# A change to a kernel

A Trainium2 kernel in raw Bass. Each change is traced through the code before it is run; then its result is given, and at the end why.

## The inputs

From the reference program:

~~~python
kernel_name = 'mk_adaln_attn_ffn_d1_seqx_r4_3b4c06'
~~~

The reference program's inputs, by name, type and shape:

~~~text
x: float32 [32, 64, 1024]
itok_B_0_2: int32 [32]
itok_B_0_7: int32 [32]
L0_cond_W: float32 [1024, 1024]
L0_cond_lora_A: float32 [5, 1024, 32]
L0_cond_lora_B_w: float32 [1024, 32]
L0_attn_w_qkv: float32 [1536, 1024]
L0_attn_b_qkv: float32 [1536]
L0_attn_w_o: float32 [1024, 1024]
L0_attn_b_o: float32 [1024]
L0_cond2_W: float32 [1024, 1024]
L0_cond2_Wr: float32 [8, 1024]
L0_cond2_A: float32 [8, 16, 1024]
L0_cond2_B: float32 [8, 1024, 16]
L0_ffn_W_base: float32 [1024, 1024]
L0_ffn_b_base: float32 [1024]
L0_ffn_W_router: float32 [8, 1024]
L0_ffn_A: float32 [8, 16, 1024]
L0_ffn_B: float32 [8, 1024, 16]
~~~

## The kernel

This version passes the check below. Parts that the changes do not touch are left out, as marked.

~~~python
import numpy as np
import concourse.bass as bass
from concourse import mybir
from collections import namedtuple
from contextlib import ExitStack
F32 = mybir.dt.float32
F32R = mybir.dt.float32r
BF16 = mybir.dt.bfloat16
I32 = mybir.dt.int32
ALU = mybir.AluOpType
ACT = mybir.ActivationFunctionType
AX = mybir.AxisListType
P = 128
BATCH, SEQ, D = 32, 64, 1024
TOK = BATCH * SEQ
UNITS = TOK // P
BPU = P // SEQ
KT = D // P
HEADS, KVH, HD = 32, 8, 32
GRP = HEADS // KVH
# ... lines 21 to 23 left out
BANK = 512
NCH = QKV // BANK
# ... lines 26 to 28 left out
GATED = EXP + ERS
FOUT = D + GATED
FCOLS = FOUT + GATED
FCH = 256
# ... lines 33 to 36 left out
HALF = KT // 2
def need(engine, semaphore, value):
    if isinstance(value, int) and value <= 0:
        return
    engine.wait_ge(semaphore, value)
Programs = namedtuple("Programs", "sync scalar gpsimd vector tensor")
def build(nc, a):
    with ExitStack() as ctx:
        names = {}
        def sem(name):
            if name not in names:
                names[name] = ctx.enter_context(nc.semaphore(name))
            return names[name]
        a = dict(a, attn=nc.dram_tensor("attn_scratch", (UNITS, P, KT * P), F32, kind="Internal").ap())
        psum = ctx.enter_context(nc.psum_tensor("psum", [P, 8, BANK], F32))
        with ExitStack() as shared:
            _, lb1_h = (shared.enter_context(nc.sbuf_tensor(n, shape, dt)) for n, shape, dt in (
                ("slots_0_1", [P, 2, D], F32), ("lb_h", [P, KT, P], F32R)))
        ring = ctx.enter_context(nc.sbuf_tensor("ring", [P, 4, D], F32))
        with ExitStack() as shared:
            _, x1, x1_out, a_raw, index = (shared.enter_context(nc.sbuf_tensor(n, shape, dt)) for n, shape, dt in (
                ("x_place", [P, 2, D], F32), ("x1", [P, D], F32), ("x1_out", [P, D], F32),
                ("a_raw", [P, BPU, KT, LR], F32), ("index", [1, BATCH], I32)))
        with ExitStack() as shared:
            _, wo_raw = (shared.enter_context(nc.sbuf_tensor(n, shape, F32)) for n, shape in (
                ("c_h_place", [P, 4, D]), ("wo_raw", [P, 2, D])))
        c = ctx.enter_context(nc.sbuf_tensor("c_high_low", [P, 2, 2, KT, FCH], F32R))
        c_h, c_l = c[:, 0, :, :, :], c[:, 1, :, :, :]
        with ExitStack() as second:
            fold2 = fold_ffn(nc, a, sem, second, psum, ring, c, wo_raw)
            forward, begin_forward, first_weights = feed_forward(nc, a, sem, second, psum, ring, c_h, c_l, wo_raw, x1, x1_out, fold2)
# ... lines 68 to 74 stand in the diff
            def _(sp):
                for stage in (folding1, attend, folding2, forward):
                    stage.sync(sp)
            @block.scalar
            def _(act):
                for stage in (folding1, attend, folding2, forward):
                    stage.scalar(act)
            @block.gpsimd
            def _(pool):
                for stage in (folding1, attend, folding2, forward):
                    stage.gpsimd(pool)
            @block.vector
            def _(dve):
                for stage in (folding1, attend, folding2, forward):
                    stage.vector(dve)
            @block.tensor
            def _(pe):
                for stage in (folding1, attend, folding2, forward):
                    stage.tensor(pe)
def halves(c, b):
    flat = c[:, b, :, :].rearrange("p k c -> p (k c)")
    return flat[:, 0:D], flat[:, D:2 * D]
def by_tile(flat):
    return flat.rearrange("p (k t) -> p k t", k=KT)
class Fold:
# ... lines 100 to 102 left out
    FIRST = 4
    def __init__(self, sem, tag, psum, ring, c, odd, w_dram, c_dram, lb_dram, last_width,
                 w_raw, w_h, w_l, lb_h, lb_l, out_h, out_l, lora_h, lora_l, sums=None):
        self.psum, self.ring, self.c, self.c_h, self.c_l, self.odd = psum, ring, c, c[:, 0, :, :, :], c[:, 1, :, :, :], odd
        self.w_dram, self.c_dram, self.lb_dram, self.last_width = w_dram, c_dram, lb_dram, last_width
        self.w_raw, self.w_h, self.w_l, self.lb_h, self.lb_l = w_raw, w_h, w_l, lb_h, lb_l
        self.out_h, self.out_l, self.lora_h, self.lora_l = out_h, out_l, lora_h, lora_l
        self.chunks = c_dram.shape[0]
        self.sums = sums
        if sums is not None:
# ... lines 113 to 118 left out
        self.w_loaded = [sem(f"{tag}_w_loaded{k}") for k in range(KT)]
        self.w_high, self.w_low = sem(f"{tag}_w_high"), sem(f"{tag}_w_low")
        self.chunk_loaded = [sem(f"{tag}_chunk_loaded{h}") for h in range(2)]
        self.chunk_high, self.chunk_low = sem(f"{tag}_chunk_high"), sem(f"{tag}_chunk_low")
# ... lines 123 to 134 left out
    def buffer(self, e):
        return (e + self.odd) % 2
    def half(self, h):
        return slice(h * HALF, (h + 1) * HALF)
    def raw_chunk(self, h):
        return self.ring[:, h, :].rearrange("p (k c) -> p k c", k=HALF)
    def first_ps(self, i):
        return self.psum[:, i % self.FIRST, i // self.FIRST * FCH:(i // self.FIRST + 1) * FCH] if i < KT else self.psum[:, self.FIRST, 0:FCH]
# ... lines 143 to 146 left out
    def load_chunk(self, sp, ch, h):
        sp.dma_start(self.raw_chunk(h), self.c_dram[bass.ds(ch, 1), :, self.half(h), :].rearrange("o p k c -> (o p) k c")).then_inc(self.chunk_loaded[h], 16)
    def load_next_chunk(self, sp, ch):
        for h in range(2):
            sp.wait_ge(self.chunk_low, 2 * ch - 1 + h)
            self.load_chunk(sp, ch, h)
    def load_w(self, sp, k):
        sp.dma_start(self.w_raw[k], self.w_dram[:, k, :]).then_inc(self.w_loaded[k], 16)
    def load_lora(self, sp):
        sp.dma_start(self.lb_raw, self.lb_dram).then_inc(self.lb_loaded, 16)
    def high_half(self, act, ch, e, h):
        act.wait_ge(self.chunk_loaded[h], 16 * (ch + 1))
        act.activation(self.c_h[:, self.buffer(e), self.half(h), :], self.raw_chunk(h), ACT.Copy).then_inc(self.chunk_high, 1)
# ... lines 160 to 162 left out
    def high_w(self, act, k):
        act.wait_ge(self.w_loaded[k], 16)
        act.activation(self.w_h[:, k, :], self.w_raw[k], ACT.Copy).then_inc(self.w_high, 1)
    def high_lora(self, act):
        act.wait_ge(self.lb_loaded, 16)
        act.wait_ge(self.w_low, KT)
# ... lines 169 to 171 left out
    def high_out(self, act, i, j, e, width, src):
        dst = self.out_h(i, j, e, width) if i < KT else self.lora_h(j, e, width)
        act.activation(dst, src, ACT.Copy).then_inc(self.out_high, 1)
    def copy_side(self, act, ch, e, i, width):
# ... lines 176 to 178 left out
        act.activation(self.sums[:, i % self.GROUP, 0:width], self.tile_ps(e, i, 2 * width)[:, width:2 * width], ACT.Copy).then_inc(self.copied, 1)
    def high_first(self, act):
        for i in range(self.TILES):
            act.wait_ge(self.done, i + 1 + (self.FIRST if i < self.FIRST else 0))
            if self.FIRST <= i < KT:
                act.wait_ge(self.out_low, i - self.FIRST + 1)
# ... lines 185 to 205 left out
    def low_half(self, dve, ch, e, h):
        dve.wait_ge(self.chunk_high, 2 * ch + h + 1)
        high = self.c_h[:, self.buffer(e), self.half(h), :]
        dve.tensor_tensor(self.c_l[:, self.buffer(e), self.half(h), :], self.raw_chunk(h), high.bitcast(F32), ALU.subtract).then_inc(self.chunk_low, 1)
# ... lines 210 to 212 left out
    def low_lora(self, dve):
        dve.wait_ge(self.lb_high, 1)
        high = self.lb_h[:, :, 0:self.lr].bitcast(F32)
        if self.narrow:
            dve.tensor_copy(self.lb_l[:, :, 0:self.high_cols], self.lb_h[:, :, 0:self.high_cols].bitcast(F32))
            dve.memset(self.lb_l[:, :, self.high_cols:P].bitcast(F32), 0.0)
            low = self.lb_h[:, :, self.high_cols:P]
        else:
            low = self.lb_l[:, :, :]
        dve.tensor_tensor(low, self.lb_raw, high, ALU.subtract).then_inc(self.lb_low, 1)
    def low_out(self, dve, i, j, e, width, src):
        pairs = [(self.out_l(i, j, e, width), self.out_h(i, j, e, width), src)] if i < KT else self.lora_l(j, e, width, src)
        for lo, hi, part in pairs:
# ... lines 226 to 249 left out
    def low_w(self, dve, k):
        dve.wait_ge(self.w_high, k + 1)
        dve.tensor_tensor(self.w_l[:, k, :], self.w_raw[k], self.w_h[:, k, :].bitcast(F32), ALU.subtract).then_inc(self.w_low, 1)
    def products(self, pe, out, i, k, e, width, start, only=None, beside=False):
        cols = slice(i * P, (i + 1) * P)
        sh, sl = (self.w_h[:, k, cols], self.w_l[:, k, cols]) if i < KT else (self.lb_h[:, k, :], self.lb_l[:, k, :])
        ch, cl = (c[:, self.buffer(e), k, 0:width] for c in (self.c_h, self.c_l))
        if beside:
            both = self.c[:, :, self.buffer(e), k, 0:width]
            passes = ((sh, both, out), (sl, ch, out[:, 0:width]))
        elif i == KT and self.narrow:
            passes = ((sh, ch, out), (sl, cl, out))
        else:
            passes = ((sh, ch, out), (sh, cl, out), (sl, ch, out))
        for n in range(len(passes)) if only is None else (only,):
            stationary, moving, to = passes[n]
            mm = pe.matmul(to, stationary, moving, start=start and n == 0, stop=k == KT - 1 and n == len(passes) - 1, skip_group_check=True)
        if k == KT - 1 and n == len(passes) - 1:
            mm.then_inc(self.done, 1)
        return mm
    def first(self, pe, k):
        if k % HALF == 0:
            pe.wait_ge(self.chunk_low, k // HALF + 1)
        for n in range(3):
            if n == 0:
                pe.wait_ge(self.w_high, k + 1)
            elif n == 2:
                pe.wait_ge(self.w_low, k + 1)
            for i in range(KT):
                self.products(pe, self.first_ps(i), i, k, 0, FCH, k == 0 and i < self.FIRST, n)
    def first_lora(self, pe):
        pe.wait_ge(self.lb_low, 1)
        for k in range(KT):
            self.products(pe, self.first_ps(KT), KT, k, 0, FCH, k == 0)
    def later(self, pe):
        def step(j, e, width, last):
            ch = 2 * j + e
            for g in range(0, self.TILES, self.GROUP):
                for k in range(KT):
                    if g == 0 and k % HALF == 0:
                        pe.wait_ge(self.chunk_low, 2 * ch + k // HALF + 1)
                    for i in range(g, g + self.GROUP):
                        if k == 0 and not (isinstance(ch, int) and ch == 1 and g == 0):
                            pe.wait_ge(self.out_low, ch * self.TILES + i + 1 - 2 * self.GROUP)
                        beside = last and self.sums is not None
                        mm = self.products(pe, self.tile_ps(e, i, 2 * width if beside else width), i, k, e, width, k == 0, beside=beside)
                    if last and g + self.GROUP == self.TILES and k < KT - 1:
                        mm.then_inc(self.w_free, 1)
        self.later_chunks(pe, step)
def fold_qkv(nc, a, sem, keep, psum, ring, c, lb_h):
    def sb(name, shape, dt=F32R, stack=keep):
        return stack.enter_context(nc.sbuf_tensor(name, shape, dt))
    with nc.sbuf_tensor("w_raw", [P, KT, D], F32) as raw:
        w_raw = [raw[:, k, :] for k in range(KT)]
    chunks = QKV // FCH
    p1_h, p1_l = sb("p1_h", [P, chunks - 1, KT, FCH]), sb("p1_l", [P, chunks - 1, KT, FCH])
    end_h, end_l = sb("end_h", [P, KT, FCH + BPU * LR]), sb("end_l", [P, KT, FCH + BPU * LR])
    pb = sb("pb", [P, QKV])
    with ExitStack() as st:
        w_h, w_l = sb("w_h", [P, KT, D], stack=st), sb("w_l", [P, KT, D], stack=st)
        lb_l = sb("lb_l", [P, KT, P], stack=st)
    def part(p1, end):
        def columns(i, j, e, w):
            if isinstance(j, int) and 2 * j + e == chunks - 1:
                return end[:, i, 0:w]
            return p1[:, bass.ds(2 * j + e, 1), i, :].rearrange("p o c -> p (o c)")
        return columns
    def up(j, e, w):
        return pb[:, bass.ds((2 * j + e) * FCH, w)]
    def low_rows(j, e, w, src):
        r = slice(LR, 2 * LR)
        out = up(j, e, w)[r]
        return [(out, out, src[r])]
    fold = Fold(sem, "f1", psum, ring, c, 0, a["w_cond"], a["wqkv_t"], a["lora_b"], FCH,
# ... lines 324 to 343 stand in the diff
        fold.high_first(act)
        fold.high_later(act, begin_next)
# ... lines 346 to 361 stand in the diff
    return Programs(sync, scalar, gpsimd, vector, tensor)
def load_unit(sp, sem, a, ring, u, half):
    cols = slice(half * HALF * P, (half + 1) * HALF * P)
    sp.dma_start(ring[:, 3, cols], a["x_t"][bass.ds(u, 1), :, half * HALF:(half + 1) * HALF, :]
                 .rearrange("o p k t -> (o p) (k t)")).then_inc(sem(f"x_in{half}"), 16)
def attention(nc, a, sem, keep, psum, ring, c_h, c_l, a_raw, index, fold1, fold2):
    def sb(name, shape, dt=F32):
        return keep.enter_context(nc.sbuf_tensor(name, shape, dt))
    w_h, w_l, pb = fold1.weights_h, fold1.weights_l, fold1.pb
    x_raw = by_tile(ring[:, 3, :])
    x_h, x_l = (by_tile(part) for part in halves(c_h, 0))
    a_h, a_l = (w[1][:, :, FCH:FCH + BPU * LR] for w in (w_h, w_l))
    low4 = sb("low4", [P, 4, LR])
    lows = sb("lows", [P, P], F32R)
    qkv = sb("qkv", [P, QKV])
    b_bc = sb("b_bc", [P, QKV])
# ... lines 378 to 393 left out
    mask_r = sb("mask_r", [P, BANK], BF16)
    mask_f = prob[:, 0, :, :, :].rearrange("p g c k -> p (g c k)")
    out = [psum[:, n, :].rearrange("p (o c) -> p o c", o=2) for n in range(2)] + [psum[:, 2, 0:FCH], psum[:, 3, 0:FCH]]
    down_ps = psum[:, 3, FCH:FCH + BPU * LR]
# ... lines 398 to 412 left out
        sem(n) for n in ("s_done", "s_max", "s_sub", "s_exp", "s_sum", "s_inv", "s_norm"))
# ... lines 414 to 436 left out
    def sync(sp):
# ... lines 438 to 446 left out
        def step(u, main, score, value, nxt):
# ... lines 448 to 451 left out
            if score and not value:
                sp.wait_ge(fold2.chunk_low, 2)
                for k in range(fold2.early):
                    fold2.load_w(sp, k)
            if score and not main:
                sp.wait_ge(half_done, 2 * UNITS)
                for k in range(fold2.early, KT):
                    fold2.load_w(sp, k)
                sp.wait_ge(x_low, 2 * UNITS)
                fold2.load_lora(sp)
                sp.wait_ge(fold2.w_low, fold2.early)
# ... lines 463 to 468 left out
        sp.wait_ge(fold1.lb_low, 1)
        for half in range(2):
            load_unit(sp, sem, a, ring, 0, half)
        sp.wait_ge(fold1.done, fold1.TILES * (fold1.chunks - 1))
# ... lines 473 to 475 left out
        sp.wait_ge(fold1.done, fold1.TILES * fold1.chunks)
# ... lines 477 to 481 left out
        sp.wait_ge(stored, 16 * UNITS)
    def high_x(act, u, half):
        act.wait_ge(x_in[half], 16 * (u + 1))
        need(act, half_done, 2 * u + half - 1)
        act.activation(x_h[:, ks(half), :], x_raw[:, ks(half), :], ACT.Copy).then_inc(x_high, 1)
    def high_a(act, u):
        act.wait_ge(a_in, 32 * (u + 1))
        need(act, low_done, u)
        act.activation(a_h[:, :, :].rearrange("p k (b r) -> p b k r", b=BPU), a_raw[:, :, :, :], ACT.Copy).then_inc(a_high, 1)
# ... lines 491 to 494 left out
    def scalar(act):
        def queries(v, turn, at, n0, n1):
            return act.activation(q_h[:, :, n0:n1, :].rearrange("p b n t -> p n b t"), q_ps(turn, at, n1 - n0), ACT.Copy)
        def values_out(w, b):
# ... lines 499 to 501 left out
            act.activation(attn[:, :, b, :], s_ps[:, b, :].rearrange("p (k t) -> p k t", k=KT), ACT.Copy).then_inc(pv_out, 1)
        def probs_high(w, b):
            act.wait_ge(pt_done, 2 * w + b + 1)
            act.activation(pt_h[:, :, :, :, :].rearrange("p q j g t -> p q (j g t)"), t_ps[:, :, :], ACT.Copy).then_inc(pt_high, 1)
# ... lines 506 to 514 left out
        def step(u, main, score, value, nxt):
# ... lines 516 to 518 left out
            if score:
                act.wait_ge(qkv_out, v + 1)
                act.activation(v_hl[:, 0, :, :, :, :].rearrange("p q j h d -> p (q j h d)"), qkv[:, QK:QKV], ACT.Copy).then_inc(v_high, 1)
# ... lines 522 to 535 left out
            if score:
                act.wait_ge(qk_t, 3 * v + 1)
                need(act, k_low, v)
                act.activation(keys[:, :], t_ps[:, 0, 0:QUADS * P], ACT.Copy).then_inc(k_out, 1)
# ... lines 540 to 543 left out
                for c in range(4):
                    act.activation(k_h[:, :, :, c, :].rearrange("p q b t -> p (q b) t"), k_tiles(), ACT.Copy, scale=hmask[:, c:c + 1]).then_inc(k_high, 1)
# ... lines 546 to 566 left out
            if main:
# ... lines 568 to 573 left out
                act.activation(lows[:, :], low_ps, ACT.Copy).then_inc(low_high, 1)
# ... lines 575 to 577 left out
            elif main:
                act.wait_ge(half_done, 2 * UNITS)
# ... lines 580 to 582 left out
        act.activation(mask_l[:, :], mask_f[:, BANK:BANK + P], ACT.Copy).then_inc(mask_ready, 1)
        fold2.high_chunk(act, 0, 0)
        steps(act, step)
    def gpsimd(pool):
        def split_x(u, half):
            pool.wait_ge(x_high, 2 * u + half + 1)
            pool.tensor_tensor(x_l[:, ks(half), :], x_raw[:, ks(half), :], x_h[:, ks(half), :].bitcast(F32), ALU.subtract).then_inc(x_low, 1)
        def split_a(u):
            pool.wait_ge(a_high, u + 1)
            pool.tensor_tensor(a_l[:, :, :].rearrange("p k (b r) -> p b k r", b=BPU), a_raw[:, :, :, :],
                               a_h[:, :, :].bitcast(F32).rearrange("p k (b r) -> p b k r", b=BPU), ALU.subtract).then_inc(a_low, 1)
# ... lines 594 to 598 left out
        def step(u, main, score, value, nxt):
            v = u - 1
            if score:
                pool.wait_ge(rot_re, v + 1)
                pool.tensor_tensor(roped[:, :, :, 0], roped[:, :, :, 0], rot_t[:, 0, :, :], ALU.subtract).then_inc(rotated, 1)
# ... lines 604 to 617 left out
        pool.wait_ge(fold1.done, fold1.TILES * fold1.chunks)
# ... lines 619 to 621 left out
    def vector(dve):
        def rotate(v, part):
# ... lines 624 to 626 left out
            last.then_inc((rot_re, rot_im)[part], 1)
        def probs_low(w, b):
            dve.wait_ge(pt_high, 2 * w + b + 1)
            dve.tensor_tensor(pt_l[:, :, :, :, :].rearrange("p q j g t -> p q (j g t)"), t_ps[:, :, :],
                              pt_h[:, :, :, :, :].bitcast(F32).rearrange("p q j g t -> p q (j g t)"), ALU.subtract).then_inc(pt_low, 1)
        def queries(v, turn, at, n0, n1):
            dve.tensor_tensor(q_l[:, :, n0:n1, :].rearrange("p b n t -> p n b t"), q_ps(turn, at, n1 - n0),
                              q_h[:, :, n0:n1, :].bitcast(F32).rearrange("p b n t -> p n b t"), ALU.subtract).then_inc(qk_low, 1)
# ... lines 635 to 638 left out
        def inverse_sum(v, b, summed=False):
            dve.wait_ge(s_exp, 2 * v + b + 1)
            if not summed:
                dve.tensor_reduce(row(ssum, b), flat(b), AX.X, ALU.add).then_inc(s_sum, 1)
                dve.wait_ge(s_sum, UNITS + b if isinstance(v, int) and v == UNITS - 1 else v + 1)
            dve.reciprocal(row(sinv, b), row(ssum, b)).then_inc(s_inv, 1)
        def step(u, main, score, value, nxt):
# ... lines 646 to 650 left out
            if score:
# ... lines 652 to 658 left out
                dve.tensor_tensor(v_hl[:, 1, :, :, :, :].rearrange("p q j h d -> p (q j h d)"), qkv[:, QK:QKV],
                                  v_hl[:, 0, :, :, :, :].rearrange("p q j h d -> p (q j h d)").bitcast(F32), ALU.subtract).then_inc(v_low, 1)
# ... lines 661 to 673 left out
            if score:
# ... lines 675 to 694 left out
                scores = s_ps[:, :, :].rearrange("p g (c k) -> p (g c) k", k=SEQ)
                def less_max(b):
                    dve.wait_ge(s_done, 2 * v + b + 1)
                    dve.tensor_reduce(row(smax, b), scores, AX.X, ALU.max).then_inc(s_max, 1)
                    dve.wait_ge(s_max, 2 * v + b + 1)
                    dve.tensor_tensor(flat(b), scores, row(smax, b).unsqueeze(2).to_broadcast([P, 2 * KVH, SEQ]), ALU.subtract).then_inc(s_sub, 1)
# ... lines 701 to 711 left out
            if main:
                dve.wait_ge(low_high, u + 1)
                rows = slice(2 * LR, 3 * LR)
                dve.tensor_tensor(lows[rows, :], low_ps[rows, :], lows[rows, :].bitcast(F32), ALU.subtract).then_inc(low_ready, 1)
# ... lines 716 to 719 left out
                for n in range(NCH):
                    dve.wait_ge(qkv_done, NCH * u + n + 1)
                    to, bias = (t[:, n * BANK:(n + 1) * BANK].rearrange("p (o c) -> p o c", o=2) for t in (qkv, b_bc))
                    dve.tensor_tensor(to, out[n] if n < NCH - 1 else psum[:, 2:4, 0:FCH], bias, ALU.add).then_inc(bank_out if n < NCH - 1 else qkv_out, 1)
        fold2.low_chunk(dve, 0, 0)
        steps(dve, step)
    def tensor(pe):
# ... lines 727 to 738 left out
        def project(u, k, part):
            if k % HALF == 0 and part == 0:
                pe.wait_ge(x_low, 2 * u + k // HALF + 1)
            if k == 0 and part == 0:
                pe.wait_ge(a_low, u + 1)
            if isinstance(u, int) and u == 0 and part == 0:
                pe.wait_ge(fold1.out_low, (fold1.chunks - 1) * fold1.TILES + max(k + 1, 2 * fold1.GROUP))
            for n, p in parts(k)[part]:
                first = k == 0 and p == 0
# ... lines 748 to 753 left out
                mm = pe.matmul(to, sx[:, k, :], moving(w, n, k), start=first, stop=False, skip_group_check=True)
                if k == KT - 1 and n == 3 and p == len(PASSES) - 1:
                    mm.then_inc(low_done, 1)
            if k == KT - 1 and part == 0:
                transpose_down(u)
            if k % HALF == HALF - 1 and part == len(PASSES) - 1:
                mm.then_inc(half_done, 1)
        def transpose_qk(v, turns):
# ... lines 762 to 765 left out
            for turn in turns:
# ... lines 767 to 769 left out
                for at, n in enumerate(tiles):
                    col = (QUADS * GRP + int(n[1]) if isinstance(n, str) else n) * P
                    mm = pe.transpose(t_ps[:, to, at * P:(at + 1) * P], flat[:, col:col + P], ident[:, :])
                mm.then_inc(qk_t, 1)
        def scores(v, b):
# ... lines 775 to 780 left out
            for g in range(2):
                pe.matmul(s_ps[:, g, :], mask_l[:, :], mask_r[:, :], start=True, stop=False)
                for q in range(QUADS):
                    o = s_ps[:, g, q * 4 * SEQ:(q + 1) * 4 * SEQ]
                    cols = slice(q * GRP + 2 * g, q * GRP + 2 * g + 2)
                    for n, (qq, kk) in enumerate(((q_h, k_h), (q_h, k_l), (q_l, k_h))):
                        mm = pe.matmul(o, qq[:, b, cols, :].rearrange("p g t -> p (g t)"), kk[:, q, b, :, :].rearrange("p c t -> p (c t)"),
                                       start=False, stop=q == QUADS - 1 and n == 2)
            mm.then_inc(s_done, 1)
        def transpose_p(v, b):
# ... lines 791 to 793 left out
            for q in range(QUADS):
                for j in range(2):
                    for g in range(2):
                        at = (j * 2 + g) * P
                        c = q * 4 + j * 2
                        mm = pe.transpose(t_ps[:, q, at:at + P], prob[:, b, g, c:c + 2, :].rearrange("p c k -> p (c k)"), ident[:, :])
            mm.then_inc(pt_done, 1)
        def attend(v, b):
# ... lines 802 to 807 left out
            for vv, pp in ((vb_h, pt_h), (vb_l, pt_h), (vb_h, pt_l)):
                if pp is pt_l:
                    pe.wait_ge(pt_low, 2 * v + b + 1)
                for q in range(QUADS):
                    for j in range(2):
                        mm = pe.matmul(s_ps[:, b, q * 4 * SEQ:(q + 1) * 4 * SEQ], vv[:, b, q, j, :, :].rearrange("p c d -> p (c d)"),
                                       pp[:, q, j, :, :].rearrange("p g t -> p (g t)"), start=n == 0, stop=pp is pt_l and j == 1, skip_group_check=True)
                        n += 1
            mm.then_inc(pv_done, 1)
        def transpose_down(u):
            if isinstance(u, int) and u == 0:
                pe.wait_ge(const_in, 16 * len(consts))
                pe.wait_ge(mask_ready, 1)
                pe.wait_ge(fold1.out_low, fold1.chunks * fold1.TILES)
            pe.wait_ge(low_copied, u + 1)
            pe.transpose(low_ps, low4[:, :, :].rearrange("p n r -> p (n r)"), ident[:, :]).then_inc(low_t, 1)
        def up(u):
            pe.wait_ge(low_ready, u + 1)
            for n in range(4):
                cols = pb[:, n * BANK:(n + 1) * BANK].rearrange("p (o c) -> p o c", o=2) if n < 2 else pb[:, (n + 2) * FCH:(n + 3) * FCH]
                mm = pe.matmul(out[n], lows[:, :], cols, start=False, stop=True, skip_group_check=True)
                if n != 2:
                    mm.then_inc(qkv_done, 1)
# ... lines 831 to 836 stand in the diff
            fold2.first(pe, KT - 2)
            attend(v, 0)
            fold2.first(pe, KT - 1)
            transpose_p(v, 1)
            pe.wait_ge(pv_out, 2 * v + 1)
            fold2.first_lora(pe)
            attend(v, 1)
        def step(u, main, score, value, nxt):
            if not main and not score:
                last_values()
# ... lines 847 to 853 stand in the diff
                        project(u, k, part)
                if not main and k < KT - 2:
                    if k == 0:
                        pe.wait_ge(qkv_out, UNITS)
                    fold2.first(pe, k)
            if main:
                up(u)
        steps(pe, step)
        pe.wait_ge(pv_out, 2 * UNITS)
    return Programs(sync, scalar, gpsimd, vector, tensor), begin
def fold_ffn(nc, a, sem, keep, psum, ring, c, wo_raw):
    def sb(name, shape, dt=F32R):
        return keep.enter_context(nc.sbuf_tensor(name, shape, dt))
    early = [wo_raw[:, 1, :], ring[:, 0, :], ring[:, 1, :]]
    with nc.sbuf_tensor("w2_raw", [P, KT - len(early), D], F32) as raw:
        w_raw = early + [raw[:, k, :] for k in range(KT - len(early))]
    g_h, g_l = sb("g_h", [P, FOUT]), sb("g_l", [P, FOUT])
    lb_h, lb_l = sb("lb2_h", [P, KT, P]), sb("lb2_l", [P, KT, P])
    spare = sb("spare", [P, (KT - 1) * D - 2 * FOUT - 2 * KT * P], F32)
    sums, spare = spare[:, 0:Fold.GROUP * GATED].rearrange("p (n c) -> p n c", c=GATED), spare[:, Fold.GROUP * GATED:]
    w_h, w_l = sb("w2_h", [P, KT, D]), sb("w2_l", [P, KT, D])
    fr_h, fr_l = sb("fr_h", [P, KT, FCOLS]), sb("fr_l", [P, KT, FCOLS])
    def part(fr):
        return lambda i, j, e, w: fr[:, i, bass.ds((2 * j + e) * FCH, w)] if w == FCH else fr[:, i, FOUT:FCOLS]
    def up(g):
        return lambda j, e, w: g[:, bass.ds((2 * j + e) * FCH, w)]
    fold = Fold(sem, "f2", psum, ring, c, 1, a["w_2"], a["last_t"], a["b2_up"], GATED,
                w_raw, w_h, w_l, lb_h, lb_l, part(fr_h), part(fr_l), up(g_h),
                lambda j, e, w, src: [(up(g_l)(j, e, w), up(g_h)(j, e, w), src)], sums)
    fold.fr_h, fold.fr_l, fold.g_h, fold.g_l, fold.spare, fold.early = fr_h, fr_l, g_h, g_l, spare, len(early)
    return fold
def folding_ffn(fold, begin_next, first_weights):
    def sync(sp):
        def step(j, e, width, last):
            if j > 0:
                fold.load_next_chunk(sp, 2 * j + e)
        fold.later_chunks(sp, step)
    def scalar(act):
        fold.high_first(act)
        fold.high_later(act, begin_next, lambda: first_weights[0](act))
# ... lines 894 to 913 left out
def load_attn(sp, sem, a, ring, u, half):
    cols = slice(half * HALF * P, (half + 1) * HALF * P)
    sp.dma_start(ring[:, 3, cols], a["attn"][bass.ds(u, 1), :, cols].rearrange("o p c -> (o p) c")).then_inc(sem(f"at_in{half}"), 16)
def load_tokens(sp, sem, a, ring, u):
    sp.dma_start(ring[:, 2, :], a["x_tok"][bass.ds(u, 1), :, :].rearrange("o p d -> (o p) d")).then_inc(sem("xt_in"), 16)
def feed_forward(nc, a, sem, keep, psum, ring, c_h, c_l, wo_raw, x1, x1_out, fold2):
    def sb(name, shape, dt=F32):
        return keep.enter_context(nc.sbuf_tensor(name, shape, dt))
# ... lines 922 to 928 left out
    fr_h, fr_l, g_h, g_l = fold2.fr_h, fold2.fr_l, fold2.g_h, fold2.g_l
# ... lines 930 to 934 left out
    x1t_h, x1t_l = (by_tile(part) for part in halves(c_l, 1))
    bo_bc, bb_bc = take(D), take(D)
    ident = take(P)
    before = take(EXP, EXP)
# ... lines 939 to 947 left out
    b_ps = psum[:, 0:3, :]
# ... lines 949 to 952 left out
    w_high, w_low = sem("w4_high"), sem("w4_low")
# ... lines 954 to 956 left out
    x1_ready, x1_t, x1_high, x1_low, x1_biased = (sem(n) for n in ("x1_ready", "x1_t", "x1_high", "x1_low", "x1_biased"))
    lang_step, f_done, up_done, base_done = sem("lang_step"), sem("f_done"), sem("up_done"), sem("base_done")
    route_step, route_exp = sem("route_step"), sem("route_exp")
    z_t, z_high, z_low = sem("z_t"), sem("z_high"), sem("z_low")
    out_ready, out_stored = sem("out_ready"), sem("out_stored")
    FIRST = 4
    ROUTE_STEPS = 13
# ... lines 964 to 967 left out
    weights += [(fr_h[:, ks, D:FOUT], fr_l[:, ks, D:FOUT]) for ks in (slice(0, HALF), slice(HALF, KT))] + [(bf_h[:, :], bf_l[:, :])]
    def steps(engine, step):
        step(0, True, False, True)
        with engine.Fori(1, UNITS - 1) as u:
            step(u, True, True, True)
        step(UNITS - 1, True, True, False)
        step(UNITS, False, True, False)
    def ks(half):
        return slice(half * HALF, (half + 1) * HALF)
    def sync(sp):
# ... lines 978 to 981 left out
        sp.wait_ge(fold2.w_low, KT)
        for dst, src in consts:
            sp.dma_start(dst, src).then_inc(consts_in, 16)
        for n in range(WEIGHTS):
            at, times = weight_slot(n)
            if n < 2:
                sp.wait_ge(fold2.done, fold2.TILES * (fold2.chunks - 1))
            elif n < 4:
                sp.wait_ge(fold2.chunk_low, 2 * fold2.chunks - 3 + n)
            else:
                sp.wait_ge(w_low, n - 3 if n < KT else n - 1)
            dst, src = weight_piece(ring, wo_raw, a, n)
            sp.dma_start(dst, src).then_inc(w_in[at], 16)
        def step(u, main, gating, nxt):
            v = u - 1
            if nxt:
                for half in range(2):
                    sp.wait_ge(at_low, 2 * u + half + 1)
# ... lines 1000 to 1010 stand in the diff
        act.activation(at_h[:, ks(half), :], at_raw[:, ks(half), :], ACT.Copy).then_inc(at_high, 1)
    def high_weight(act, n):
        at, times = weight_slot(n)
        act.wait_ge(w_in[at], 16 * times)
        act.activation(weights[n][0], weight_piece(ring, wo_raw, a, n)[0], ACT.Copy).then_inc(w_high, 1)
    def low_weight(dve, n):
        dve.wait_ge(w_high, n + 1)
        dve.tensor_tensor(weights[n][1], weight_piece(ring, wo_raw, a, n)[0], weights[n][0].bitcast(F32), ALU.subtract).then_inc(w_low, 1)
    def high_first(act):
        for n in range(FIRST):
            act.wait_ge(fold2.w_free, n + 1)
            high_weight(act, n)
    def low_first(dve):
        for n in range(FIRST):
            low_weight(dve, n)
# ... lines 1026 to 1028 left out
    def scalar(act):
        def gated(v, r):
            act.wait_ge(route_step, (v * 2 + r) * ROUTE_STEPS + 3)
            act.activation(ex[:, :], ex[:, :], ACT.Exp).then_inc(route_exp, 1)
            act.wait_ge(z_t, 2 * v + r + 1)
            act.activation(zt_h[:, :], z_ps[:, 0:P], ACT.Copy).then_inc(z_high, 1)
        def step(u, main, gating, nxt):
            v = u - 1
            if gating:
                gated(v, 0)
                gated(v, 1)
            if main:
                for half in range(2):
                    act.wait_ge(x1_t, 2 * u + half + 1)
                    act.activation(x1t_h[:, ks(half), :].rearrange("p k t -> p (k t)"), x_ps[:, half, :], ACT.Copy).then_inc(x1_high, 1)
                    if not gating:
                        high_weight(act, KT + half)
                if not gating:
                    high_weight(act, WEIGHTS - 1)
            if nxt:
                high_attn(act, u + 1, 0)
                high_attn(act, u + 1, 1)
        for n in range(FIRST, KT):
            high_weight(act, n)
        steps(act, step)
    def gpsimd(pool):
        def split_attn(u, half):
            pool.wait_ge(at_high, 2 * u + half + 1)
            pool.tensor_tensor(at_l[:, ks(half), :], at_raw[:, ks(half), :], at_h[:, ks(half), :].bitcast(F32), ALU.subtract).then_inc(at_low, 1)
# ... lines 1058 to 1060 left out
        def step(u, main, gating, nxt):
            if main:
                pool.wait_ge(x1_ready, 2 * u + 2)
                need(pool, out_stored, 16 * u)
                pool.tensor_tensor(x1_out[:, :], x1[:, :], bb_bc[:, :], ALU.add).then_inc(x1_biased, 1)
# ... lines 1066 to 1074 left out
    def vector(dve):
# ... lines 1076 to 1078 left out
        dve.tensor_tensor(lang_bias[:, :, :], experts[:, :].unsqueeze(1).to_broadcast([P, UNITS, EXP]),
                          lang_f[:, :].unsqueeze(2).to_broadcast([P, UNITS, EXP]), ALU.is_equal).then_inc(lang_step, 1)
# ... lines 1081 to 1085 left out
        def route(v, r):
            steps_before = (v * 2 + r) * ROUTE_STEPS
            count = [0]
            def link(instruction):
                count[0] += 1
                instruction.then_inc(route_step, 1)
                dve.wait_ge(route_step, steps_before + count[0])
            at = r * GATED
            logits, down = b_ps[:, 2, at:at + EXP], b_ps[:, 2, at + EXP:at + GATED]
            if r == 0:
                dve.wait_ge(f_done, v + 1)
# ... lines 1097 to 1118 left out
            dve.tensor_tensor(zt_l[:, :], z_ps[:, 0:P], zt_h[:, :].bitcast(F32), ALU.subtract).then_inc(z_low, 1)
        def residual(u, half):
# ... lines 1121 to 1125 left out
            cols = slice(half * BANK, (half + 1) * BANK)
            dve.tensor_tensor(x1[:, cols], w_ps[:, half, :], x_raw[:, cols], ALU.add).then_inc(x1_ready, 1)
        def split_x1(u, half):
            dve.wait_ge(x1_high, 2 * u + half + 1)
            dve.tensor_tensor(x1t_l[:, ks(half), :].rearrange("p k t -> p (k t)"), x_ps[:, half, :],
                              x1t_h[:, ks(half), :].rearrange("p k t -> p (k t)").bitcast(F32), ALU.subtract).then_inc(x1_low, 1)
        def step(u, main, gating, nxt):
            v = u - 1
            if gating:
                route(v, 0)
            if main:
                residual(u, 0)
            if gating:
                route(v, 1)
            if main:
                split_x1(u, 0)
                residual(u, 1)
                if not gating:
                    low_weight(dve, KT)
            if gating:
                dve.wait_ge(x1_biased, v + 1)
                for n in range(2):
                    cols = slice(n * BANK, (n + 1) * BANK)
                    dve.wait_ge(base_done, 2 * v + n + 1)
                    dve.tensor_tensor(x1_out[:, cols], b_ps[:, n, :], x1_out[:, cols], ALU.add).then_inc(out_ready, 1)
            if main:
                split_x1(u, 1)
            if main and not gating:
                for n in range(KT + 1, WEIGHTS):
                    low_weight(dve, n)
        steps(dve, step)
    def tensor(pe):
        def project(u, n, k):
            if n == 0 and k % HALF == 0:
                pe.wait_ge(at_low, 2 * u + k // HALF + 1)
            if n == 0 and isinstance(u, int) and u == 0:
                pe.wait_ge(w_low, k + 1)
            if k == 0:
                need(pe, x1_ready, 2 * u - 1 + n)
            for s, w in ((at_h, wo_h), (at_h, wo_l), (at_l, wo_h)):
                mm = pe.matmul(w_ps[:, n, :], s[:, k, :], w[:, k, n * BANK:(n + 1) * BANK],
                               start=k == 0 and s is at_h and w is wo_h, stop=k == KT - 1 and s is at_l)
            if k == KT - 1:
                mm.then_inc(wo_done, 1)
        def transpose_z(v, r):
            pe.wait_ge(route_step, (v * 2 + r + 1) * ROUTE_STEPS)
            need(pe, z_low, 2 * v + r)
            pe.transpose(z_ps[:, 0:P], z[:, :, :].rearrange("p e r -> p (e r)"), ident[:, :]).then_inc(z_t, 1)
        def second_up(v):
            pe.wait_ge(z_low, 2 * v + 1)
            for n in (2, 0, 1):
                cols = slice(n * BANK, min((n + 1) * BANK, FOUT))
                o = b_ps[:, 2, GATED:2 * GATED] if n == 2 else b_ps[:, n, :]
                for s, w in ((zt_h, g_h), (zt_h, g_l), (zt_l, g_h)):
                    mm = pe.matmul(o, s[:, :], w[:, cols], start=False, stop=n == 2 and s is zt_l, skip_group_check=n == 2)
                if n == 2:
                    mm.then_inc(up_done, 1)
        def last_up(v):
            pe.wait_ge(z_low, 2 * v + 2)
            for n in range(2):
                for s, w in ((zt_h, bf_h), (zt_h, bf_l), (zt_l, bf_h)):
                    mm = pe.matmul(b_ps[:, n, :], s[:, :], w[:, n * BANK:(n + 1) * BANK], start=False, stop=s is zt_l)
                mm.then_inc(base_done, 1)
        def transpose_x1(u, half):
            pe.wait_ge(x1_ready, 2 * u + half + 1)
            need(pe, x1_low, 2 * u - 1 + half)
            for k in range(half * HALF, (half + 1) * HALF):
# ... lines 1193 to 1222 stand in the diff
                if main:
                    project(u, 0, k)
                    if not gating and k < HALF:
                        project(u, 1, k)
            if gating:
                second_up(v)
            for k in range(KT):
                if k == 6:
                    if gating:
                        transpose_z(v, 1)
                    if main:
                        transpose_x1(u, 0)
                if main and (gating or k >= HALF):
                    project(u, 1, k)
            if gating:
                last_up(v)
            if main:
# ... lines 1240 to 1246 stand in the diff
def kernel(**inputs):
    import concourse.bacc as bacc
    from concourse.bass_utils import run_bass_kernel_spmd
    arrays = layout({k: np.asarray(v) for k, v in inputs.items()})
    nc = bacc.Bacc("TRN2", target_bir_lowering=False, num_devices=1, dynamic_dma_scratch_size=1024)
    tensors = {n: nc.dram_tensor(f"in_{n}", v.shape, mybir.dt.from_np(v.dtype), kind="ExternalInput").ap() for n, v in arrays.items()}
    tensors["out"] = nc.dram_tensor("out", (UNITS, P, D), F32, kind="ExternalOutput").ap()
    build(nc, tensors)
    r = run_bass_kernel_spmd(nc, [{f"in_{n}": v for n, v in arrays.items()}], core_ids=[0])
    return r.results[0]["out"].reshape(BATCH, SEQ, D)
def layout(x):
    def by_k(w):
        return w.reshape(KT, P, -1).transpose(1, 0, 2)
    def heads_first(w):
        w = w.reshape(QUADS, 4, GRP, HD, -1)
        return w.transpose(0, 2, 1, 3, 4).reshape(HEADS * HD, -1)
    tok = x["x"].reshape(UNITS, P, D)
# ... lines 1264 to 1267 left out
    last = np.concatenate([x["L0_ffn_W_base"], x["L0_ffn_W_router"], x["L0_ffn_A"].reshape(ERS, D)])
    gate2 = np.concatenate([x["L0_cond2_Wr"], x["L0_cond2_A"].reshape(ERS, D)])
# ... lines 1270 to 1277 left out
    part = np.arange(P)
    out = {
        "x_t": tok.reshape(UNITS, P, KT, P).transpose(0, 3, 2, 1),
        "x_tok": tok,
        "labeler": x["itok_B_0_2"].reshape(1, BATCH),
        "language": x["itok_B_0_7"].reshape(UNITS, BPU).T,
        "w_cond": by_k(x["L0_cond_W"]),
        "wqkv_t": by_k(w_qkv.T).reshape(P, KT, QKV // FCH, FCH).transpose(2, 0, 1, 3),
# ... lines 1286 to 1306 left out
~~~

## The check

Each version is built for the chip and then run in the instruction-level simulator with its race detector on. The run must end, and the outputs must be finite and agree with the reference within bounds. A version can fail by a data race, a semaphore race, a deadlock, NaN or inf, wrong values, a read of memory that it has not written, or a refusal by the build. The simulator fills memory that was never written with NaN and refuses most reads of bytes that still belong to an earlier tile. The race detector takes semaphore waits and drains, with what follows from them, as order. Queue order serves between TensorE's matmuls and transposes, except in the row-tile case below; on another engine it does not order a compute instruction's write after an earlier compute instruction's read, whatever the distance. It also counts as data races, when nothing orders them, two engines on one PSUM bank and 32-partition quadrant, reads included; two matmuls from different row tiles of one tiling mode into one bank and quadrant; and two Pool instructions in which different Q7 cores both read or both write the same 16 partitions, the cores being counted from each operand's start partition. A wait on an engine's compute instruction covers its earlier compute instructions. Most reads of SBUF or PSUM bytes last written under another tensor's name are refused, padding included.

## Change 1, to the kernel above

~~~diff
--- before.py
+++ after.py
@@ -68,7 +68,7 @@
         with ExitStack() as first:
             fold1 = fold_qkv(nc, a, sem, first, psum, ring, c, lb1_h)
             attend, begin_attend = attention(nc, a, sem, first, psum, ring, c_h, c_l, a_raw, index, fold1, fold2)
-        folding1 = folding_qkv(fold1, begin_attend)
+        folding1 = folding_qkv(fold1, sem, begin_attend)
         folding2 = folding_ffn(fold2, begin_forward, first_weights)
         with nc.Block() as block:
             @block.sync
@@ -324,20 +324,37 @@
                 w_raw, w_h, w_l, lb_h, lb_l, part(p1_h, end_h), part(p1_l, end_l), up, low_rows)
     fold.weights_h, fold.weights_l, fold.pb = (p1_h, end_h), (p1_l, end_l), pb
     return fold
-def folding_qkv(fold, begin_next):
+def folding_qkv(fold, sem, begin_next):
+    lead_in, lead_high, lead_low = sem("f1_lead_in"), sem("f1_lead_high"), sem("f1_lead_low")
+    w0_in, w0_high = sem("f1_w0_in"), sem("f1_w0_high")
+    raw, high, low = fold.raw_chunk(0), fold.c_h[:, fold.buffer(0), 0:HALF, :], fold.c_l[:, fold.buffer(0), 0:HALF, :]
+    left, right = slice(0, BANK), slice(BANK, D)
     def sync(sp):
-        for k in range(KT):
-            if k < 2:
-                fold.load_chunk(sp, 0, k)
+        source = fold.c_dram[0, :, 0:HALF, :]
+        sp.dma_start(raw[:, 0:1, :], source[:, 0:1, :]).then_inc(lead_in, 16)
+        sp.dma_start(fold.w_raw[0][:, left], fold.w_dram[:, 0, left]).then_inc(w0_in, 16)
+        sp.dma_start(fold.w_raw[0][:, right], fold.w_dram[:, 0, right]).then_inc(fold.w_loaded[0], 16)
+        sp.dma_start(raw[:, 1:HALF, :], source[:, 1:HALF, :]).then_inc(fold.chunk_loaded[0], 16)
+        for k in range(1, KT):
+            if k == 2:
+                fold.load_chunk(sp, 0, 1)
             fold.load_w(sp, k)
         fold.load_lora(sp)
         def step(j, e, width, last):
             fold.load_next_chunk(sp, 2 * j + e)
         fold.later_chunks(sp, step)
     def scalar(act):
-        for k in range(KT):
-            if k < 2:
-                fold.high_half(act, 0, 0, k)
+        act.wait_ge(lead_in, 16)
+        act.activation(high[:, 0:1, :], raw[:, 0:1, :], ACT.Copy).then_inc(lead_high, 1)
+        act.wait_ge(w0_in, 16)
+        act.activation(fold.w_h[:, 0, left], fold.w_raw[0][:, left], ACT.Copy).then_inc(w0_high, 1)
+        act.wait_ge(fold.w_loaded[0], 16)
+        act.activation(fold.w_h[:, 0, right], fold.w_raw[0][:, right], ACT.Copy).then_inc(fold.w_high, 1)
+        act.wait_ge(fold.chunk_loaded[0], 16)
+        act.activation(high[:, 1:HALF, :], raw[:, 1:HALF, :], ACT.Copy).then_inc(fold.chunk_high, 1)
+        for k in range(1, KT):
+            if k == 2:
+                fold.high_half(act, 0, 0, 1)
             fold.high_w(act, k)
         fold.high_chunk(act, 1, 1)
         fold.high_lora(act)
@@ -346,16 +363,35 @@
     def gpsimd(pool):
         pass
     def vector(dve):
-        for k in range(KT):
-            if k < 2:
-                fold.low_half(dve, 0, 0, k)
+        dve.wait_ge(lead_high, 1)
+        dve.tensor_tensor(low[:, 0:1, :], raw[:, 0:1, :], high[:, 0:1, :].bitcast(F32), ALU.subtract).then_inc(lead_low, 1)
+        fold.low_w(dve, 0)
+        dve.wait_ge(fold.chunk_high, 1)
+        dve.tensor_tensor(low[:, 1:HALF, :], raw[:, 1:HALF, :], high[:, 1:HALF, :].bitcast(F32), ALU.subtract).then_inc(fold.chunk_low, 1)
+        for k in range(1, KT):
+            if k == 2:
+                fold.low_half(dve, 0, 0, 1)
             fold.low_w(dve, k)
         fold.low_chunk(dve, 1, 1)
         fold.low_lora(dve)
         fold.low_first(dve)
         fold.low_later(dve)
+    def lead(pe):
+        pe.wait_ge(lead_high, 1)
+        pe.wait_ge(w0_high, 1)
+        for n in range(3):
+            if n == 1:
+                pe.wait_ge(lead_low, 1)
+            elif n == 2:
+                pe.wait_ge(fold.w_low, 1)
+            for i in range(KT):
+                if n == 0 and i == KT // 2:
+                    pe.wait_ge(fold.w_high, 1)
+                fold.products(pe, fold.first_ps(i), i, 0, 0, FCH, i < fold.FIRST, n)
+        pe.wait_ge(fold.chunk_low, 1)
     def tensor(pe):
-        for k in range(KT):
+        lead(pe)
+        for k in range(1, KT):
             fold.first(pe, k)
         fold.first_lora(pe)
         fold.later(pe)
@@ -831,6 +867,8 @@
         BESIDE = {(0, 0): [(transpose_p, 2, 0)], (1, 0): [(attend, 2, 0), (transpose_p, 2, 1)],
                   (2, 1): [(attend, 2, 1), (transpose_qk, 1, (0, 1))], (3, 1): [(transpose_qk, 1, (2,))],
                   (4, 0): [(scores, 1, 0)], (5, 1): [(scores, 1, 1)]}
+        BESIDE_FIRST = {(3, 1): [(transpose_qk, 1, (0, 1))], (4, 1): [(transpose_qk, 1, (2,))],
+                        (5, 0): [(scores, 1, 0)], (6, 1): [(scores, 1, 1)]}
         def last_values():
             v = UNITS - 1
             transpose_p(v, 0)
@@ -847,7 +885,7 @@
                 return
             for k in range(KT):
                 for part in range(3):
-                    for what, back, which in BESIDE.get((k, part), []):
+                    for what, back, which in (BESIDE_FIRST if score and not value else BESIDE).get((k, part), []):
                         if (back == 1 and score) or (back == 2 and value):
                             what(u - back, which)
                     if main:
@@ -1000,11 +1038,16 @@
                     load_attn(sp, sem, a, ring, u + 1, half)
                 sp.wait_ge(x1_ready, 2 * u + 2)
                 load_tokens(sp, sem, a, ring, u + 1)
-            if gating:
+            if gating and main:
                 sp.wait_ge(out_ready, 2 * v + 2)
                 sp.dma_start(a["out"][bass.ds(v, 1), :, :].rearrange("o p d -> (o p) d"), x1_out[:, :]).then_inc(out_stored, 16)
+            elif gating:
+                for n in range(2):
+                    cols = slice(n * BANK, (n + 1) * BANK)
+                    sp.wait_ge(out_ready, 2 * v + n + 1)
+                    sp.dma_start(a["out"][v, :, cols], x1_out[:, cols]).then_inc(out_stored, 16)
         steps(sp, step)
-        sp.wait_ge(out_stored, 16 * UNITS)
+        sp.wait_ge(out_stored, 16 * (UNITS + 1))
     def high_attn(act, u, half):
         act.wait_ge(at_in[half], 16 * (u + 1))
         need(act, wo_done, 2 * u)
@@ -1193,30 +1236,54 @@
                 at = (k % HALF) * P
                 mm = pe.transpose(x_ps[:, half, at:at + P], x1[:, k * P:(k + 1) * P], ident[:, :])
             mm.then_inc(x1_t, 1)
+        def piece(u, n, k):
+            for s, w in ((x1t_h, fr_h), (x1t_h, fr_l), (x1t_l, fr_h)):
+                first = k == 0 and s is x1t_h and w is fr_h
+                if first and n < 2:
+                    need(pe, out_ready, 2 * u - 1 + n)
+                cols = slice(n * BANK, min((n + 1) * BANK, FCOLS))
+                mm = pe.matmul(b_ps[:, n, 0:cols.stop - cols.start], s[:, k, :], w[:, k, cols],
+                               start=first, stop=n == 2 and k == KT - 1 and s is x1t_l)
+            return mm
+        def forward_last(u):
+            need(pe, route_step, 2 * u * ROUTE_STEPS)
+            pe.wait_ge(x1_low, 2 * u + 1)
+            for n in (2, 0):
+                for k in range(HALF):
+                    piece(u, n, k)
+            pe.wait_ge(x1_low, 2 * u + 2)
+            for k in range(HALF, KT):
+                mm = piece(u, 2, k)
+            mm.then_inc(f_done, 1)
+            for k in range(HALF, KT):
+                piece(u, 0, k)
+            piece(u, 1, 0)
+            transpose_z(u, 0)
+            for k in range(1, HALF):
+                piece(u, 1, k)
+            second_up(u)
+            for k in range(HALF, KT - 1):
+                piece(u, 1, k)
+            transpose_z(u, 1)
+            piece(u, 1, KT - 1)
+            last_up(u)
         def forward(u):
             need(pe, route_step, 2 * u * ROUTE_STEPS)
-            def piece(n, k):
-                for s, w in ((x1t_h, fr_h), (x1t_h, fr_l), (x1t_l, fr_h)):
-                    first = k == 0 and s is x1t_h and w is fr_h
-                    if first and n < 2:
-                        need(pe, out_ready, 2 * u - 1 + n)
-                    cols = slice(n * BANK, min((n + 1) * BANK, FCOLS))
-                    mm = pe.matmul(b_ps[:, n, 0:cols.stop - cols.start], s[:, k, :], w[:, k, cols],
-                                   start=first, stop=n == 2 and k == KT - 1 and s is x1t_l)
-                return mm
             for half in range(2):
                 pe.wait_ge(x1_low, 2 * u + half + 1)
                 if isinstance(u, int) and u == 0:
                     pe.wait_ge(w_low, KT + half + 1)
                 for k in range(half * HALF, (half + 1) * HALF):
-                    mm = piece(2, k)
+                    mm = piece(u, 2, k)
                 if half == 1:
                     mm.then_inc(f_done, 1)
                 for n in range(2):
                     for k in range(half * HALF, (half + 1) * HALF):
-                        piece(n, k)
+                        piece(u, n, k)
         def step(u, main, gating, nxt):
             v = u - 1
+            if not main:
+                return
             for k in range(KT):
                 if gating and k == 6:
                     transpose_z(v, 0)
@@ -1240,7 +1307,10 @@
                 transpose_x1(u, 1)
                 if isinstance(u, int) and u == 0:
                     pe.wait_ge(fold2.out_low, fold2.chunks * fold2.TILES)
-                forward(u)
+                if nxt:
+                    forward(u)
+                else:
+                    forward_last(u)
         pe.wait_ge(consts_in, 16 * len(consts))
         steps(pe, step)
     return Programs(sync, scalar, gpsimd, vector, tensor), begin, (high_first, low_first)
~~~

### Trace

1. The hunks, in order.
 - `folding_qkv(fold1, sem, begin_attend)`: one extra argument.
 - `folding_qkv`: the first half chunk is split into k=0 and k=1..3, and `w_raw[0]` into columns 0:512 and 512:1024. New semaphores are `f1_lead_in`, `f1_lead_high`, `f1_lead_low`, `f1_w0_in`, `f1_w0_high`. A new `lead(pe)` replaces `fold.first(pe, 0)`.
 - Attention: `BESIDE_FIRST` moves the transposes and scores of the step with `score and not value`.
 - Feed-forward `sync`: the last unit's store is split in two, and the final wait becomes `16 * (UNITS + 1)`.
 - Feed-forward `tensor`: `piece` takes `u`; `forward_last` takes unit 15 and the gating of the final step; `step` returns early when `not main`.

2. Loads in `folding_qkv.sync`. `raw` is `ring[:, 0, :]` viewed as [P, 4, 256]. `raw[:, 0:1, :]` and `source[:, 0:1, :]` are [128, 1, 256]; the rest are [128, 3, 256]. Each DMA has its own semaphore at 16: `lead_in`, `w0_in`, `w_loaded[0]`, `chunk_loaded[0]`. So no two in-flight DMAs share a count. `chunk_loaded[0]` still gets 16 for chunk 0, and `high_half` for chunk ch waits `16 * (ch + 1)`. Counts hold. `load_chunk(sp, 0, 1)` now comes at k=2, after w1; ACT likewise runs `high_half(act, 0, 0, 1)` at k=2. No cycle there.

3. ACT and DVE totals. `chunk_high` gets one from `high[:, 1:HALF, :]` and one from `high_half(…, 1)`: 2, as before. `w_high` gets one for k=0, from the right half. Does that cover the left half? `w0_high` is earlier on ACT, and a wait on an engine's instruction covers earlier ones. DVE `low_w(dve, 0)` waits `w_high >= 1`, reading both halves of `w_raw[0]` and `w_h`. Both loads landed before ACT read them, so DVE inherits that order. `low_half(dve,0,0,1)` waits `chunk_high >= 2*0+1+1 = 2`. Good.

4. DVE order: `lead_low`, then `w_low` = 1, then `chunk_low` = 1. ACT needs nothing from DVE here; PE needs `w_low` 1 before `chunk_low` 1. No inversion.
 The reload of `raw_chunk(0)` waits `chunk_low >= 2*ch - 1 + h`: for ch=1, h=0 that is 1. Reaching 1 covers the `lead_low` subtract, as an earlier DVE instruction, and the ACT reads through `chunk_high`.

5. `lead(pe)`. For n=0, i=0..3 use `w_h[:, 0, 0:512]`, exactly `left`; at i=4 PE waits `w_high >= 1` before columns 512 on. Moving is `c_h[:, buffer(0), 0, 0:256]`, covered by `lead_high`. For n=1 moving is `c_l` at k=0, with `lead_low` waited. For n=2 `w_l` at k=0, with `w_low >= 1`.
 `first_ps(i)`: bank i%4, half i//4. `start` is `i < 4` and n == 0, matching `k == 0 and i < self.FIRST` in `first`. Banks 0..3 clear once and i=4..7 overwrite under clear bits. `products` increments `done` only at k=7, so nothing is lost.
 In `first(pe, 1)`, `k % HALF` is 1, so no `chunk_low` wait occurs; `lead` closes it with `pe.wait_ge(fold.chunk_low, 1)`. At k=4 the wait is `chunk_low >= 2`.
 `fold.first` for `fold2` is unaffected.

6. Is `fold.c_h[:, fold.buffer(0), 0:HALF, :]` then sliced again legal? `c_h` is an AP and the slices are plain. Activation shapes [128,1,256] agree. `c_dram[0, :, 0:HALF, :]` is an integer index into DRAM, [128, 4, 256], matching.

7. `BESIDE_FIRST`. It is taken when `score and not value`. Values of `value` in attention's `steps` are not printed, but the early flag pattern (back 2 needs `value`) makes it the step u=1. Old places: transpose_qk (0,1) at (2,1), (2,) at (3,1), scores 0 at (4,0), 1 at (5,1). New: (3,1), (4,1), (5,0), (6,1). Order stays transposes, then scores 0, then scores 1. Only back==1 entries are kept; back==2 ones would be skipped with `value` false.
 Could a later placement deadlock? Something PE does between the old and new place would have to wait on their results. Between them are `project(u, k, part)` calls. At k=4, part 0, `project` waits `x_low >= 2u+2`. Does `x_low` for half 1 depend on the scores of v? `high_x` needs `half_done`, `x_in` and ACT order.

8. That ACT order matters. ACT's score block waits `qk_t >= 3*v+1`, which PE raises after the transposes. If ACT (or Pool) performs `high_x(u, 1)` after that wait, `x_low` would not come before (3,1). Transposes at (3,1) precede (4,0), so `qk_t` 1 and 2 are already raised. `transpose_qk (2,)` at (4,1) and scores at (5,0), (6,1) follow (4,0).
 When is x for unit u split? `high_x(act, u, half)` for u+1 needs `half_done >= 2u+half-1` in its own index: for unit 1, half 0 needs 1, half 1 needs 2. So unit 1's halves are made available once unit 0's halves are done. The pattern of prefetching during step u for u+1 under `nxt` suggests x for step 1 is split in step 0. The deciding ACT and Pool lines are left out. Within a step, half 0 of u+1 needs `half_done >= 2u+1`, raised after k=3 part 2, and sits on ACT perhaps between score actions.

9. Could ACT in step 1 block on `half_done` ahead of score work that PE now wants? `half_done` for half 0 rises at (3,2) and for half 1 at (7,2). PE's beside calls at (4,1), (5,0), (6,1) wait on ACT for queries and keys. ACT waiting `half_done >= 2u+1` is met at (3,2), before (4,1). If ACT waited for (7,2) before score work, the old placement would hang as well, since (5,1) precedes it. PE moves later only, so the new danger is solely PE waits between the old and new places: `x_low` at (4,0), and `a_low`, `out_low`, `low_copied` only at k=0 or 7. At k=7, part 0, `transpose_down` follows all score calls in both tables. The (4,0) wait is for data of unit u, which `load_unit` in the preceding step feeds.

10. PSUM overlap from `BESIDE_FIRST`: `t_ps` and `s_ps` users are the same and in the same order, with their waits inside the functions; back==2 users do not run. Order is semaphore-based, not slot-based.

11. Stores. For the last gating step v = 15: `out_ready` waits are 31 and 32. `out_ready` increments per column half n: 2v+1, 2v+2. Each store reads only its columns. The DMAs total 15*16 + 32 = 272 = 16*17, matching `16 * (UNITS + 1)`. In between, does any wait on `out_stored` see a mixed count? Pool waits `16*u` for u up to 15: 240, reached only by the first 15 stores; the split stores follow Pool's own bias through `out_ready`, so they cannot fill in for it. `a["out"][v, :, cols]` has integer v=15, since `step(UNITS, …)` passes an int. Shapes [128,512] agree.

12. `forward_last(15)`, called where `nxt` is False with `main` and `gating` True. First `need(route_step, 2*15*13 = 390)`: unit 14 routing, done in that step by DVE. Then `x1_low >= 31`; pieces n=2, n=0 for k 0..3; `piece(15, 0, 0)` waits `out_ready >= 29`, so bank 0 of unit 14 has been consumed. DVE order in step 15: `split_x1(u,0)`, `residual(u,1)`, out adds for v=14, `split_x1(u,1)`. PE finished `last_up(14)` and `transpose_x1(u,1)` earlier, so both can advance. Then `x1_low >= 32`, bank 2 completes, `f_done` = 16.

13. Gating in the tail. DVE in step 16: `route(15,0)` waits `f_done >= 16`, reads b_ps bank 2 and raises `route_step`. PE writes banks 0, 1 meanwhile: different from 2. `piece(15,1,0)` needs `out_ready >= 30`, met. `transpose_z(15,0)` waits `route_step >= 31*13`, `z_low >= 30`. Pieces 1..3 then `second_up(15)` with `z_low >= 31`; its accumulation order is bank 2, then 0 and 1.
 Bank 0 is complete over k; bank 1 has had `start` at k=0, and up products add with `start=False`: sums commute. In bank 2, `second_up` writes columns GATED:2*GATED of a group opened by `first` with n=2, `cols` up to FCOLS; DVE's reads of that bank for route(15,0) are closed by `z_low`. `up_done` feeds route(15,1).

14. `transpose_z(15,1)` waits `route_step >= 32*13`, `z_low >= 31`. Does the group check object to `stop=False` accumulations in bank 1 interleaved with another bank's? Transposes go to `z_ps`, whose bank is not printed among 0:3 of `b_ps`; in the passing loop `transpose_z(v,0)` also ran while b_ps groups of banks 0, 1 were open. `last_up` closes them with `stop`, raising `base_done` 31, 32. Is `z_low >= 32` reachable? DVE splits after `z_high`, after `z_t` = 32. Yes.

15. Final DVE adds: `x1_biased >= 16`, `base_done`, then `out_ready` 31, 32. While DVE reads bank 0, PE has issued its bank-1 matmuls only; that pattern is unchanged. After the early return PE has no step 16 work, and every item of that step (both transposes, both ups) now sits in `forward_last`. None is doubled.

16. `transpose_z` in `forward_last` while DVE works on `z_ps` and `x_ps`: DVE's `split_x1(15,1)` read precedes `x1_low` 32, waited on. ACT `gated(15,*)` is in step 16, after its x1t copies.

17. The changed places close on the printed lines. The riskiest new access is PE's early read of `w_h[:, 0, left]`, closed by `pe.wait_ge(w0_high, 1)`. What remains is the moved scores, whose ACT and Pool partners are partly unseen. The forecast is a pass.

Verdict before the run: it passes the check (chance of passing: 80 in 100).

### Result

The version passed the check. It also gave the right result on a Trainium2 chip.

## Why change 1 passed

A near version failed with a data race:

~~~text
RaceCondition: Single-core race (core 0)
WRITE(lb2_h) without proper synchronization with prior op READ(lb2_h) which is PE instruction #7433, but this WRITE is only synchronized with PE instructions through #7431.
Prior Instruction I-5917 :  PE Matmult out=[dt.float32@psum_set+512:[[4096, 128], [1, 512]]] in=[dt.float32r@g_l_set+512:[[1160, 128], [1, 512]], dt.float32r@lb2_h_set:[[1024, 128], [1, 128]]] start_tensor_calc=False stop_tensor_calc=False tile_size=(128, 128) tile_position=(0, 0) 
[cut]
~~~

From that version to this one:

~~~diff
--- before.py
+++ after.py
@@ -1215,7 +1215,7 @@
             need(pe, z_low, 2 * v + r)
             pe.transpose(z_ps[:, 0:P], z[:, :, :].rearrange("p e r -> p (e r)"), ident[:, :]).then_inc(z_t, 1)
-        def second_up(v, banks=(2, 0, 1)):
+        def second_up(v):
             pe.wait_ge(z_low, 2 * v + 1)
-            for n in banks:
+            for n in (2, 0, 1):
                 cols = slice(n * BANK, min((n + 1) * BANK, FOUT))
                 o = b_ps[:, 2, GATED:2 * GATED] if n == 2 else b_ps[:, n, :]
@@ -1262,10 +1262,9 @@
             for k in range(1, HALF):
                 piece(u, 1, k)
-            second_up(u, (2,))
-            for k in range(HALF, KT):
+            second_up(u)
+            for k in range(HALF, KT - 1):
                 piece(u, 1, k)
-            second_up(u, (0,))
             transpose_z(u, 1)
-            second_up(u, (1,))
+            piece(u, 1, KT - 1)
             last_up(u)
         def forward(u):
~~~

The easiest place to break is the reuse of `zt_h` between the two routing rounds of the last unit. ACT overwrites `zt_h` in `gated(v, 1)` once its last wait, `act.wait_ge(z_t, 2 * v + r + 1)`, is met, and `z_t` is raised by the PE transpose in `transpose_z`. So every PE read of the round-0 value must stand before `transpose_z(u, 1)`.

In `forward_last` the whole `second_up(u)` does. By the check's rule, a wait on an engine's compute instruction covers its earlier compute instructions, so `z_t` = 32 covers all nine of its matmuls. DVE's write of `zt_l` reads the new `zt_h`, so it must follow ACT's copy and hence the same transpose; its own wait is among the lines left out.

The near version called `second_up(u, (1,))` after `transpose_z(u, 1)`. Its message names a write of `lb2_h` against PE #7433, a matmul into `psum_set+512` (bank 1) reading `g_l` columns from 512 and `lb2_h`; that is the `(zt_h, g_l)` pass for n=1. The printed `second_up` gives that matmul `zt_h` as its stationary operand, so `zt_h` lies in `lb2_h`, though the alias line is left out. The write is ordered only through #7431, likely the transpose, two instructions earlier.

Delaying the last `piece` of bank 1 instead is harmless: it reads `x1t_h`, `x1t_l` and the `fr` weights, not `zt_h`.

The trace in hindsight. The forecast was right. Steps 12 to 15 decided the tail by counts and order, and they hold, but none asks when ACT overwrites `zt_h`. Step 14 cites the `z_t` to `z_high` chain only for reachability, and step 17 names `w_h[:, 0, left]` as the riskiest access.

Step 9 is false in "`out_low`, `low_copied` only at k=0 or 7": `project` waits `fold1.out_low` at every k when u is 0, and never at u=1, where `BESIDE_FIRST` likely applies.

Steps 7 to 9 rested on left-out `steps`, ACT and Pool lines, and step 14 on the unprinted bank of `z_ps`. The pass settles these doubts for the simulator check; the separate chip run gave the right result.

To carry over. When matmuls are reordered around an instruction whose semaphore releases an operand buffer, check that every read of the old contents stays before that instruction on the queue, not only that each read's own data has arrived.
